# State-space mixing, routed experts, then top-k masked attention and a feed-forward layer

A Trainium2 kernel in raw Bass, and a series of changes to it. Each change is traced through the code, then its result is given.

The kernel runs three stages: a state-space scan with routing, a mixture of 64 experts, and attention with a feed-forward layer, each written as one instruction stream per engine. In `stage3` the outer loop runs over eight sequences, and `quads` walks 16 heads with four row tiles each. The tensor engine forms queries, scores, transposes and value products in PSUM banks (`bq_`, `bs`, `bp`, `by`), the vector engine applies rotary products, masks and normalises, the scalar engine takes exponents and copies, Pool adds the rotary halves, and the sync engine loads weights into `wqs`. Scores, masks and exponents run one head ahead of the values, and queries run two heads ahead. Counting semaphores order all of it; several start one or two ahead, so that a wait on a double-buffered slot names its user two steps back.

## The inputs

The reference program's inputs, by name, type and shape:

~~~text
L0_attn_x: float32 [8, 512, 256]
L0_attn_W_dt: float32 [256, 256]
L0_attn_b_dt: float32 [256]
L0_attn_W_B: float32 [256, 256]
L0_attn_W_C: float32 [256, 256]
L0_attn_A_log: float32 [256]
L0_attn_D_skip: float32 [256]
L0_ffn_router_weight: float32 [64, 256]
L0_ffn_gate_up_proj: float32 [64, 256, 192]
L0_ffn_down_proj: float32 [64, 96, 256]
L1_attn_Wq: float32 [256, 2048]
L1_attn_bq: float32 [2048]
L1_attn_Wkd: float32 [256, 64]
L1_attn_bkd: float32 [64]
L1_attn_Wku: float32 [64, 1024]
L1_attn_bku: float32 [1024]
L1_attn_Wo: float32 [2048, 256]
L1_attn_bo: float32 [256]
L1_ffn_gate_W_packed: int32 [2048, 128]
L1_ffn_gate_scales: float32 [2048, 8]
L1_ffn_up_W_packed: int32 [2048, 128]
L1_ffn_up_scales: float32 [2048, 8]
L1_ffn_down_W_packed: int32 [256, 1024]
L1_ffn_down_scales: float32 [256, 64]
~~~

## The kernel

This version passes the check below. Parts that the changes do not touch are left out, as marked.

~~~python
from contextlib import ExitStack
import numpy as np
import concourse.bass as bass
from concourse import mybir
F32 = mybir.dt.float32
BF16 = mybir.dt.bfloat16
F16 = mybir.dt.float16
I32 = mybir.dt.int32
ALU = mybir.AluOpType
ACT = mybir.ActivationFunctionType
AX = mybir.AxisListType
ds = bass.ds
P = 128
NB, S, D = 8, 512, 256
T = NB * S
TT = S // P
DC = D // P
EPS = 1e-5
NE, TOPK, CAP, FF = 64, 8, 128, 96
HI, LO = 16, 8
EG = NE // LO
ROW = D + NE
NCH = 2
NH, HD, NKV, LAT, SELD, SELK = 16, 128, 4, 64, 64, 64
G = NH // NKV
NEG = -1.0e30
GONE = -3.0e38
FN = 2048
FNC = FN // P
class Space:
    def __init__(self, nc, stack, stage=""):
        self.nc, self.stack, self.stage = nc, stack, stage
        self.sems = []
    def sb(self, name, shape, dt=F32):
        return self.stack.enter_context(self.nc.sbuf_tensor(name, shape, dt))
    def banks(self, name, n=1):
        return [self.stack.enter_context(self.nc.psum_tensor(f"{name}{i}", [P, 512], F32)) for i in range(n)]
    def sem(self, name):
        self.sems.append(self.nc.alloc_semaphore(name=self.stage + name))
        return self.sems[-1]
    def clear(self):
        self.nc.clear_and_free_semaphores(self.sems)
        self.nc.all_engine_barrier()
def stage1(nc, a, acc, xg, slots):
    xa = acc[0]
    with ExitStack() as st:
# ... lines 47 to 199 left out
        def one(ap):
            return ap.rearrange("o p t d -> (o p) t d")
        def first(n):
            return isinstance(n, int) and n == 1
        def last(n):
            return isinstance(n, int) and n == NB
        def seq(i, u):
            return i * 2 + u
        @block.sync
        def _(sy):
# ... lines 210 to 218 left out
            with sy.Fori(0, NB // 2) as i:
                for u in range(2):
                    sy.wait_ge(x_free, seq(i, u) + 1)
                    sy.dma_start(xb[:, u], one(x_v[ds(seq(i, u), 1)])).then_inc(x_in[u], 16)
            sy.wait_ge(blank_out, 16 * (NCH - 1))
        @block.gpsimd
        def _(po):
# ... lines 226 to 231 left out
            po.memset(same_hi[:], 1.0).then_inc(consts_pool, 1)
            po.iota(iota_hi[:], [[1, HI], [0, NE]], 0, 0, allow_small_or_imprecise_dtypes=True).then_inc(consts_pool, 1)
            po.iota(iota_lo[:], [[1, LO], [0, NE]], 0, 0, allow_small_or_imprecise_dtypes=True).then_inc(consts_pool, 1)
            po.iota(row1[:], [[0, 1]], 1, 1, allow_small_or_imprecise_dtypes=True).then_inc(consts_pool, 1)
            po.iota(tile_no[:], [[1, T // P]], 0, 0, allow_small_or_imprecise_dtypes=True).then_inc(consts_pool, 1)
            po.wait_ge(consts_pool, 9)
            po.affine_select(out=ident[:], in_=ident[:], compare_op=ALU.not_equal, fill=1.0, base=0,
# ... lines 239 to 246 left out
            def front(n, u, m):
                po.wait_ge(veps_done, n)
                po.tensor_tensor(rstd[:], veps[:], half_neg[:], ALU.pow).then_inc(rstd_done, 1)
                po.wait_ge(xn_done, n)
                po.wait_ge(x_in[u], m * 16)
                po.tensor_tensor(xd[:, u], xn[:, u], dskip[:].unsqueeze(1).broadcast_to([P, TT, D]),
                                 ALU.mult).then_inc(dx_done, 1)
                po.wait_ge(dx_done, n)
                po.tensor_tensor(xd[:, u], xd[:, u], xb[:, u], ALU.add).then_inc(xd_done, 1)
                po.wait_ge(xd_done, n)
                po.sem_inc(x_free, 1)
                if not first(n):
                    po.wait_ge(h_done, (n - 1) * DC)
                for c in range(DC):
                    po.wait_ge(ub_done, (n - 1) * DC + c + 1)
                    po.tensor_tensor(ux[:, c], ub[:, c], xnt[:, c], ALU.mult).then_inc(ux_done, 1)
            def back(n, u):
                po.wait_ge(veps2_done, n)
                po.tensor_tensor(rstd2[:], veps2[:], half_neg[:], ALU.pow).then_inc(rstd2_done, 1)
# ... lines 266 to 275 left out
        def _(ac):
            ac.wait_ge(consts_in, 16 * 7)
            ac.activation(a_exp[:], a_log[:], ACT.Exp).then_inc(aexp_done, 1)
            ac.wait_ge(aexp_done, 1)
            ac.mul(a_neg[:], a_exp[:], -1.0).then_inc(aneg_done, 1)
            ac.wait_ge(aneg_done, 1)
            def front(n, u, m):
                k = (n - 1) * DC
                if not first(n):
                    ac.wait_ge(ux_done, k)
                    ac.wait_ge(h_done, k)
                for c in range(DC):
                    ac.wait_ge(t_done, k + c + 1)
                    ac.copy(xnt[:, c], bank_t[c][:]).then_inc(xnt_done, 1)
                for c in range(DC):
                    ac.wait_ge(d_done, k + c + 1)
                    ac.activation(z[:, c], bank_d[c][:], ACT.Identity, bias=b_dt[:, c:c + 1]).then_inc(z_done, 1)
                for c in range(DC):
                    ac.wait_ge(z_done, k + c + 1)
                    ac.activation(az[:, c], z[:, c], ACT.Abs).then_inc(az_done, 1)
                for c in range(DC):
                    ac.wait_ge(az_done, k + c + 1)
                    ac.activation(ez[:, c], az[:, c], ACT.Exp, scale=-1.0).then_inc(ez_done, 1)
                for c in range(DC):
                    ac.wait_ge(ez_done, k + c + 1)
                    ac.activation(lz[:, c], ez[:, c], ACT.Ln, bias=1.0).then_inc(lz_done, 1)
                for c in range(DC):
                    ac.wait_ge(dt_done, k + c + 1)
                    ac.activation(abar[:, c], dt[:, c], ACT.Exp, scale=a_neg[:, c:c + 1]).then_inc(abar_done, 1)
            def back(n, u):
                for c in range(DC):
                    ac.wait_ge(t2_done, (n - 1) * DC + c + 1)
                    ac.copy(xn2t[:, c], bank_t[c][:]).then_inc(xn2t_done, 1)
                ac.wait_ge(ls_done, n)
                ac.activation(el[:], ls[:], ACT.Exp).then_inc(el_done, 1)
                ac.wait_ge(wts_done, n)
                ac.wait_ge(x1_done, n * 2)
                ac.dma_start(one(xg_v[ds(n - 1, 1)]), rows[:]).then_inc(rows_out, 16)
                ac.dma_start(one(xa_v[ds(n - 1, 1)]), x1[:]).then_inc(xa_out, 16)
            front(1, 0, 1)
            with ac.Fori(0, NB // 2 - 1) as i:
# ... lines 317 to 328 left out
            def front(n, u, m):
                k = (n - 1) * DC
                pe.wait_ge(xn_done, n)
                for c in range(DC):
                    for t in range(TT):
                        mm = pe.transpose(bank_t[c][:, t * P:(t + 1) * P], xn[:, u, t, c * P:(c + 1) * P], ident[:])
                    mm.then_inc(t_done, 1)
                pe.wait_ge(xnt_done, k + DC)
                if not first(n):
                    pe.wait_ge(z_done, k)
                    pe.wait_ge(ub_done, k)
                    pe.wait_ge(acc_free, n - 1)
                for w, banks, done in ((w_dt, bank_d, d_done), (w_b, bank_b, b_done)):
                    for m in range(DC):
                        for c in range(DC):
                            mm = pe.matmul(banks[m][:], w[:, c, m * P:(m + 1) * P], xnt[:, c],
                                           start=(c == 0), stop=(c == DC - 1))
                        mm.then_inc(done, 1)
# ... lines 347 to 405 left out
        def _(ve):
# ... lines 407 to 416 left out
            ve.tensor_reduce(same_e[:], ident[:].rearrange("p (h j) -> p j h", j=LO), AX.X, ALU.add).then_inc(same_done, 1)
            def alone(ve):
                ve.nop(nofuse=True)
            def norm(src, st_, mv_, ve_, rs_, dst, n, sems):
# ... lines 421 to 427 left out
                ve.wait_ge(s_mv, n * TT)
                ve.tensor_scalar(ve_[:], mv_[:, :, 1], EPS, None, ALU.add).then_inc(s_ve, 1)
                ve.wait_ge(s_rs, n)
                for t in range(TT):
                    ins = ve.tensor_scalar(dst(t), src(t), mv_[:, t, 0:1], rs_[:, t:t + 1], ALU.subtract, ALU.mult)
                ins.then_inc(s_out, 1)
            def front(n, u, m):
                k = (n - 1) * DC
                ve.wait_ge(x_in[u], m * 16)
                norm(lambda t: xb[:, u, t], stat, mv, veps, rstd, lambda t: xn[:, u, t], n,
                     (stat_done, mv_done, veps_done, rstd_done, xn_done))
                for c in range(DC):
                    ve.wait_ge(lz_done, k + c + 1)
                    ve.scalar_tensor_tensor(out=dt[:, c], in0=z[:, c], scalar=0.0, in1=lz[:, c],
                                            op0=ALU.max, op1=ALU.add).then_inc(dt_done, 1)
                for c in range(DC):
                    ve.wait_ge(dt_done, k + c + 1)
                    ve.wait_ge(b_done, k + c + 1)
                    ve.tensor_tensor(ub[:, c], bank_b[c][:], dt[:, c], ALU.mult).then_inc(ub_done, 1)
                for c in range(DC):
                    ve.wait_ge(ux_done, k + c + 1)
                    ve.wait_ge(abar_done, k + c + 1)
                    ve.tensor_tensor_scan(h[:, u, c], abar[:, c], ux[:, c], 0.0, ALU.mult, ALU.add).then_inc(h_done, 1)
            def back(n, u):
# ... lines 452 to 492 left out
                ve.sem_inc(q_free, 1)
                ve.tensor_scalar(qi[:], q0[:], 1023.0, None, ALU.add).then_inc(qi_done, 1)
                ve.wait_ge(bsum_done, n)
                ve.tensor_tensor(before_f[:], before_f[:], bsum[:], ALU.add).then_inc(beforef_done, 1)
                ve.wait_ge(qi_done, n)
                ve.tensor_scalar(qh[:], qi[:], 3, None, ALU.arith_shift_right).then_inc(qhl_done, 1)
                ve.tensor_scalar(ql[:], qi[:], LO - 1, None, ALU.bitwise_and).then_inc(qhl_done, 1)
                ve.wait_ge(beforef_done, n)
                ve.tensor_copy(before[:], before_f[:]).then_inc(before_done, 1)
# ... lines 502 to 505 left out
                for t in range(TT):
# ... lines 507 to 511 left out
                    ve.wait_ge(lo_done, m + 1)
                    ve.tensor_scalar(oh_v[:, t, 0], oh_lo[:], row1[:, 0:1], None, ALU.mult).then_inc(v_done, 1)
                    ve.tensor_scalar(oh_v[:, t, 1], oh_lo[:], tile_no[:, ds(m, 1)], None, ALU.mult).then_inc(v_done, 1)
                    ve.wait_ge(v_done, 2 * m + 2)
                for half in range(2):
# ... lines 517 to 554 left out
def stage2(nc, a, acc, xg, slots, wffn):
    R = 4
    PIECE = 3 * FN // NE
    with ExitStack() as st:
# ... lines 559 to 608 left out
        def known(e):
            return isinstance(e, int)
        def adds(i, j):
            return i * (R // NCH) + j // NCH
        def past(eng, sem_, value):
            if not known(value) or value > 0:
                eng.wait_ge(sem_, value)
# ... lines 616 to 624 left out
        def _(sy):
            def load(e, j):
                sy.dma_start(w_gu[:, j], gu_v[ds(e, 1)].rearrange("o p c f -> (o p) c f")).then_inc(w_in[j], 16)
                sy.dma_start(w_dn[0:FF, j], dn_v[ds(e, 1)].rearrange("o f d -> (o f) d")).then_inc(w_in[j], 16)
            for j in range(R):
                load(j, j)
# ... lines 631 to 659 left out
            def step(e, j, i):
                if not known(e) or e + R - 1 < NE:
                    gather(e + R - 1, (j + R - 1) % R)
                scatter(e, j, i)
# ... lines 664 to 668 left out
            def turned(e, j):
                ac.wait_ge(t_done, e + 1)
                ac.copy(xet[:, j % 2].rearrange("p c s -> p (c s)"), bank_t[j % 2][:, 0:DC * P]).then_inc(xet_done, 1)
            def gate(e, j):
                ac.wait_ge(gu_done, e + 1)
                ac.activation(sg[0:FF, j % 2], bank_g[j % 2][0:FF, 0:P], ACT.Silu).then_inc(sg_done, 1)
            def weigh(e, j):
                ac.wait_ge(y_done, e + 1)
                ac.activation(ys[:, j], bank_y[j % 2][:, 0:D], ACT.Copy, scale=xe[:, j, ds(e + D, 1)])\
                    .then_inc(ys_done, 1)
            def step(e, j, i):
                if not known(e) or e + 2 < NE:
                    turned(e + 2, j + 2)
                if not known(e) or e + 1 < NE:
                    gate(e + 1, j + 1)
                past(ac, added[j % NCH], (adds(i, j) - 1) * 16)
                weigh(e, j)
# ... lines 686 to 706 left out
            def down(e, j):
                pe.wait_ge(hh_done, e + 1)
                pe.matmul(bank_y[j % 2][:, 0:D], hh[0:FF, j % 2], w_dn[0:FF, j], start=True, stop=True)\
                    .then_inc(y_done, 1)
            def step(e, j, i):
                if not known(e) or e + 2 < NE:
                    turn(e + 2, j + 2, i + (j + 2) // R)
                if not known(e) or e + 1 < NE:
                    gate_up(e + 1, j + 1, i + (j + 1) // R)
                down(e, j)
# ... lines 717 to 721 left out
        def _(ve):
            def gather_index(e, j):
                ve.tensor_copy(gidx[:, j], slots[:, ds(e, 1), 0]).then_inc(gidx_done, 1)
            def scatter_index(e, j):
                ve.tensor_copy(sidx[:, j], slots[:, ds(e, 1), 1]).then_inc(sidx_done, 1)
            def hidden(e, j):
                ve.wait_ge(sg_done, e + 1)
                ve.tensor_tensor(hh[0:FF, j % 2], bank_g[j % 2][0:FF, P:2 * P], sg[0:FF, j % 2], ALU.mult)\
                    .then_inc(hh_done, 1)
            def dequantise(e):
                w = codes[:, ds(e * PIECE, PIECE)]
                ve.tensor_scalar(mag[:, 0], w, 7, None, ALU.bitwise_and).then_inc(mag_done, 1)
                ve.tensor_scalar(mag[:, 1], w, 4, 7, ALU.arith_shift_right, ALU.bitwise_and).then_inc(mag_done, 1)
                ve.tensor_scalar(sgn[:, 0], w, 8, None, ALU.bitwise_and).then_inc(mag_done, 1)
                ve.tensor_scalar(sgn[:, 1], w, 4, 8, ALU.arith_shift_right, ALU.bitwise_and).then_inc(mag_done, 1)
                ve.wait_ge(mag_done, e * 4 + 4)
# ... lines 738 to 752 left out
            def step(e, j, i):
                if not known(e) or e + 1 < NE:
                    hidden(e + 1, j + 1)
                if not known(e) or e + R - 1 < NE:
                    gather_index(e + R - 1, (j + R - 1) % R)
                past(ve, added[j % NCH], (adds(i, j) - 1) * 16)
                scatter_index(e, j)
                dequantise(e)
# ... lines 761 to 768 left out
def stage3(nc, a, acc, wffn, out):
    H2 = HD // 2
    QS = float(HD) ** -0.5
    AUG = LAT + 1
    WIDE = S + (TT - 1) * P
    with ExitStack() as st:
# ... lines 775 to 846 left out
        names = """w3_in c0 c3 wvt_done wvo_done ob_ready obias_done xs_done xt_done stat3 agg3 ve3 rs3 xn3_done xo_done
            t3_done xn3t_done kvd_done kvdt_done kvt_done kva_done qk_done qksel_done k_done krope_a krope_done kr_done
            q_done qrope_a qrope_done qr_done s_done ttr_done exp_done tp_done pte_done pv_done rec_done norm_done
            yt_done yte_done o_done x4_done stat4 agg4 ve4 rs4 xn4_done t4_done xn4t_done
            qst_done ms_done s0_done mx_done mr_done eq_done eo_done mask_done
            g_done u_done gelu_done inter_done dn_done fo_done out_done""".split()
        sems = {n: sem(n) for n in names}
        (w3_in, c0, c3, wvt_done, wvo_done, ob_ready, obias_done, xs_done, xt_done, stat3, agg3, ve3, rs3, xn3_done, xo_done,
         t3_done, xn3t_done, kvd_done, kvdt_done, kvt_done, kva_done, qk_done, qksel_done, k_done, krope_a,
         krope_done, kr_done, q_done, qrope_a, qrope_done, qr_done, s_done, ttr_done, exp_done, tp_done, pte_done,
         pv_done, rec_done, norm_done, yt_done, yte_done, o_done, x4_done, stat4, agg4, ve4, rs4, xn4_done,
         t4_done, xn4t_done, qst_done, ms_done, s0_done, mx_done, mr_done, eq_done, eo_done, mask_done,
         g_done, u_done, gelu_done, inter_done, dn_done, fo_done, out_done) = (sems[n] for n in names)
        x_in = [sem(f"x3_in{c}") for c in range(NCH)]
        wq_in = [sem(f"wq_in{j}") for j in range(4)]
        wst_in = [sem(f"wst_in{j}") for j in range(4)]
        acc_v = [x.rearrange("(b t p) d -> b p t d", t=TT, p=P) for x in acc]
        out_v = out.rearrange("b (t p) d -> b p t d", p=P)
        N_W = 16
        def one(ap):
            return ap.rearrange("o p t d -> (o p) t d")
        def quads(eng, step):
            with eng.Fori(0, 3) as g:
                for j in range(4):
                    step(g, j)
            for j in range(4):
                step(3, j)
        def alone(eng):
            eng.nop(nofuse=True)
        def following(g, j):
            return None if isinstance(g, int) and g == 3 and j == 3 else (g + (j + 1) // 4, (j + 1) % 4)
        def tiles():
            return [(o, TT - 1 - o) for o in range(TT)]
        block = nc.Block()
        block.__enter__()
        @block.sync
        def _(sy):
            for dst, src in ((wq[:], a["wq"].rearrange("(c p) n -> p c n", p=P)),
                             (wqsel[:], a["wqsel"].rearrange("(c p) n -> p c n", p=P)),
                             (wkd[:], a["L1_attn_Wkd"].rearrange("(c p) n -> p c n", p=P)),
                             (wkk[0:LAT], a["wkk"].rearrange("l (g n) -> l g n", g=NKV)),
                             (wksel[0:LAT], a["wksel"]),
                             (bq[:], a["bq"]), (bk[:], a["bk"]), (bkd[0:LAT], a["bkd"]),
                             (bqsel[0:SELD], a["bqsel"]), (bksel[0:SELD], a["bksel"]),
                             (rcos[:], a["rcos"]), (rsin[:], a["rsin"]),
                             (wo_sb, a["L1_attn_Wo"].rearrange("(h p) d -> p h d", p=P)),
# ... lines 893 to 895 left out
            def load_x(b):
                if not isinstance(b, int):
                    sy.wait_ge(xo_done, b)
                    sy.wait_ge(xn3_done, b)
                for c in range(NCH):
                    sy.dma_start(xin[c][:], one(acc_v[c][ds(b, 1)])).then_inc(x_in[c], 16)
            def stage_q(g, j):
                sy.dma_start(wqs[:, j], wq[:, :, ds((g * 4 + j) * HD, HD)]).then_inc(wq_in[j], 16)
            def stage_ffn(g, j):
                for w in range(2):
                    sy.dma_start(wst[:, j, w], wffn[:, :, ds(w * FN + (g * 4 + j) * P, P)]).then_inc(wst_in[j], 16)
            load_x(0)
            for j in range(4):
# ... lines 909 to 912 left out
            def sequence(b, more):
                if more:
                    load_x(b + 1)
                with sy.Fori(0, 3) as g:
                    for j in range(4):
                        sy.wait_ge(q_done, b * 16 + g * 4 + j + 1)
                        stage_q(g + 1, j)
                if more:
                    for j in range(4):
                        sy.wait_ge(q_done, b * 16 + 12 + j + 1)
                        stage_q(0, j)
                with sy.Fori(0, 3) as g:
                    for j in range(4):
                        sy.wait_ge(u_done, b * 16 + g * 4 + j + 1)
                        stage_ffn(g + 1, j)
                if more:
                    for j in range(4):
                        sy.wait_ge(u_done, b * 16 + 12 + j + 1)
                        stage_ffn(0, j)
                sy.wait_ge(fo_done, b * 2 + 2 + 2)
                sy.dma_start(one(out_v[ds(b, 1)]), ob[:]).then_inc(out_done, 16)
            with sy.Fori(0, NB - 1) as b:
                sequence(b, True)
# ... lines 936 to 938 left out
        def _(po):
# ... lines 940 to 955 left out
            def first_norm(b):
                po.wait_ge(ve3, b + 1)
                po.tensor_tensor(rstd3[:], veps3[:], half_neg[:], ALU.pow).then_inc(rs3, 1)
            def front(b):
                po.wait_ge(x4_done, b * 4 + 2)
                po.wait_ge(xs_done, b + 2)
                po.tensor_tensor(xo[:], xs[:], obias[:].unsqueeze(1).broadcast_to([P, TT, D]), ALU.add)\
                    .then_inc(xo_done, 1)
                for g in range(NKV):
                    po.wait_ge(krope_done, b * 4 + g + 1 + 2)
                    po.tensor_tensor(kr[:, g], ka[:], kb[:], ALU.add).then_inc(kr_done, 1)
            def rotate(b, g, j):
                c = g * 4 + j
                po.wait_ge(qrope_done, b * 16 + c + 1 + 2)
                po.tensor_tensor(qr[:, j], qa[:], qb[:], ALU.add).then_inc(qr_done, 1)
            def attention(b):
                with po.Fori(0, 4) as g:
                    for j in range(4):
                        rotate(b, g, j)
            def second_norm(b):
                po.wait_ge(ve4, b + 1)
                po.tensor_tensor(rstd4[:], veps4[:], half_neg[:], ALU.pow).then_inc(rs4, 1)
# ... lines 978 to 988 left out
        def _(ac):
            ac.sem_inc(exp_done, 2)
            ac.sem_inc(pte_done, 2)
            ac.sem_inc(yte_done, 2)
            ac.sem_inc(gelu_done, 2)
            ac.wait_ge(w3_in, 16 * N_W)
            for hp in range(NH // 2):
                ac.wait_ge(wvt_done, hp + 1)
                ac.copy(wvo[0:LAT, hp], bs[hp % 2][0:LAT, 0:D])
                ac.copy(wvo[LAT:P, hp], bs[hp % 2][0:LAT, D:2 * D]).then_inc(wvo_done, 1)
            def front(b):
                for c in range(DC):
                    ac.wait_ge(t3_done, b * 2 + c + 1)
                    ac.copy(xn3t[:, c], bq_[c][:]).then_inc(xn3t_done, 1)
            def front2(b):
                ac.wait_ge(kvd_done, b + 1)
                ac.activation(kvdt[0:LAT], by[0][0:LAT, :], ACT.Identity, bias=bkd[0:LAT]).then_inc(kvdt_done, 1)
                ac.wait_ge(qk_done, b + 1)
                ac.activation(qsel[0:SELD], bs[0][0:SELD, :], ACT.Identity, bias=bqsel[0:SELD]).then_inc(qksel_done, 1)
                ac.activation(ksel[0:SELD], bs[1][0:SELD, :], ACT.Identity, bias=bksel[0:SELD]).then_inc(qksel_done, 1)
                ac.wait_ge(kvt_done, b + 1)
                ac.copy(kva[:, :, 0:LAT], by[1][:, 0:TT * LAT].rearrange("p (t l) -> p t l", l=LAT)).then_inc(kva_done, 1)
            def select_query(b, i):
                ac.wait_ge(ms_done, b * 4 + i + 1)
                ac.wait_ge(qksel_done, b * 2 + 2)
                ac.copy(qst[0:SELD], qsel[0:SELD, ds(i * P, P)]).then_inc(qst_done, 1)
            def exponents(b, g, j, o):
                t = TT - 1 - o
                n = (t + 1) * P
                ac.wait_ge(ttr_done, (b * 16 + g * 4 + j) * 4 + o + 1 + 2)
                ac.activation(pr[:, t, 0:n], sm[:, o % 2, 0:n], ACT.Exp, bias=nm[:, o % 2], scale=-1.0)\
                    .then_inc(exp_done, 1)
            def head(b, g, j):
                k = (b * 16 + g * 4 + j) * 4
                for o, t in tiles():
                    n = (t + 1) * P
                    ac.wait_ge(tp_done, k + o + 1)
                    ac.wait_ge(pv_done, k + o + 1)
                    ac.copy(pt[:, o % 2, 0:n], bp[o % 2][:, 0:n]).then_inc(pte_done, 1)
                    if following(g, j):
                        exponents(b, *following(g, j), o)
            def turned(b):
                for t in range(TT):
                    for half in range(2):
                        ac.wait_ge(yt_done, b * 8 + t * 2 + half + 1)
                        ac.wait_ge(o_done, b * 4 + t + 1)
                        ac.copy(yt[:, t % 2, half * 4:half * 4 + 4].rearrange("p c q -> p (c q)"), bp[half][:])\
                            .then_inc(yte_done, 1)
            def turned4(b):
                for c in range(2):
                    ac.wait_ge(t4_done, b * 2 + c + 1)
                    ac.copy(xn4t[:, c], bp[c][:]).then_inc(xn4t_done, 1)
            def gelu(b, g, j):
                f = b * 16 + g * 4 + j
                ac.wait_ge(g_done, f + 1)
                ac.wait_ge(inter_done, f + 1)
                ac.activation(gl[:, j % 2], bq_[j % 2][:], ACT.Gelu_apprx_tanh).then_inc(gelu_done, 1)
            front(0)
            front2(0)
            with ac.Fori(0, TT) as i:
                select_query(0, i)
            def sequence(b, more):
                for o in range(TT):
                    exponents(b, 0, 0, o)
                quads(ac, lambda g, j: head(b, g, j))
                if more:
                    front(b + 1)
                turned(b)
                if more:
                    front2(b + 1)
                turned4(b)
                def chunk(g, j):
                    if j == 0 and more:
                        select_query(b + 1, g)
                    gelu(b, g, j)
                quads(ac, chunk)
            with ac.Fori(0, NB - 1) as b:
                sequence(b, True)
            sequence(NB - 1, False)
        @block.tensor
        def _(pe):
# ... lines 1070 to 1087 left out
            def front(b):
                pe.wait_ge(xn3_done, b + 1)
                for c in range(DC):
                    for t in range(TT):
                        mm = pe.transpose(bq_[c][:, t * P:(t + 1) * P], xn3[:, t, c * P:(c + 1) * P], ident[:])
                    mm.then_inc(t3_done, 1)
            def front2(b):
# ... lines 1095 to 1099 left out
                pe.wait_ge(x4_done, b * 4 + 2)
                alone(pe)
                for c in range(DC):
                    pe.matmul(bs[0][0:SELD, :], wqsel[:, c], xn3t[:, c], start=(c == 0), stop=(c == DC - 1))
                pe.wait_ge(kvdt_done, b + 1)
                alone(pe)
                pe.matmul(bs[1][0:SELD, :], wksel[0:LAT], kvdt[0:LAT], start=True, stop=True).then_inc(qk_done, 1)
                for t in range(TT):
                    mm = pe.transpose(by[1][:, t * LAT:(t + 1) * LAT], kvdt[0:LAT, t * P:(t + 1) * P], ident[0:LAT, 0:LAT])
                mm.then_inc(kvt_done, 1)
                for g in range(NKV):
                    pe.wait_ge(krope_done, b * 4 + g + 1)
                    alone(pe)
                    pe.matmul(bq_[g % 2][:], wkk[0:LAT, g], kvdt[0:LAT], start=True, stop=True).then_inc(k_done, 1)
            def select_scores(b, i):
                pe.wait_ge(qst_done, b * 4 + i + 1)
                pe.wait_ge(s0_done, b * 4 + i + 1)
                alone(pe)
                pe.matmul(bs[0][:], qst[0:SELD], ksel[0:SELD], start=True, stop=True).then_inc(ms_done, 1)
            def query(b, g, j):
                m = b * 16 + g * 4 + j
                pe.wait_ge(wq_in[j], (b * 4 + g) * 16 + 16)
                pe.wait_ge(qrope_done, m + 1)
                for c in range(DC):
                    mm = pe.matmul(bq_[j % 2][:], wqs[:, j, c], xn3t[:, c], start=(c == 0), stop=(c == DC - 1))
                mm.then_inc(q_done, 1)
            def scores(b, g, j, o):
                t = TT - 1 - o
                m = b * 16 + g * 4 + j
                n = (t + 1) * P
                if o == 0:
                    pe.wait_ge(qr_done, m + 1 + 1)
                pe.wait_ge(ttr_done, m * 4 + o + 1)
                pe.matmul(bs[o % 2][:, 0:n], qr[:, j, t * P:(t + 1) * P],
                          kr[:, ds(g, 1), 0:n].rearrange("p o n -> p (o n)"), start=True, stop=True)\
                    .then_inc(s_done, 1)
            def head(b, g, j):
                m = b * 16 + g * 4 + j
                k = m * 4
                def transpose(o, t):
                    pe.wait_ge(exp_done, k + o + 1 + 2)
                    pe.wait_ge(pte_done, k + o + 1)
                    for i in range(t + 1):
                        mm = pe.transpose(bp[o % 2][:, i * P:(i + 1) * P], pr[:, t, i * P:(i + 1) * P], ident[:])
                    mm.then_inc(tp_done, 1)
                def values(o, t):
                    if o == 0:
                        pe.wait_ge(norm_done, m + 1)
                    pe.wait_ge(pte_done, k + o + 1 + 2)
                    for i in range(t + 1):
                        mm = pe.matmul(by[j % 2][:, t * AUG:(t + 1) * AUG], pt[:, o % 2, i * P:(i + 1) * P], kva[:, i],
                                       start=(o == 0 and i == 0), stop=(i == t), skip_group_check=True)
                    mm.then_inc(pv_done, 1)
                for o, t in tiles():
                    transpose(o, t)
                    if following(g, j):
                        scores(b, *following(g, j), o)
                    if o > 0:
                        values(*tiles()[o - 1])
                    if o == 1 and not (isinstance(g, int) and g == 3 and j >= 2):
                        query(b, g + (j + 2) // 4, (j + 2) % 4)
                values(*tiles()[TT - 1])
            def output(b):
                pe.wait_ge(norm_done, b * 16 + 16 + 2)
                def turn(t):
                    for half in range(2):
                        pe.wait_ge(yte_done, b * 8 + t * 2 + half + 1)
                        for c in range(4):
                            hp = half * 4 + c
                            mm = pe.transpose(bp[half][:, c * P:(c + 1) * P],
                                              ym[:, t, hp * 2:hp * 2 + 2].rearrange("p h l -> p (h l)"), ident[:])
                        mm.then_inc(yt_done, 1)
                def project(t):
                    pe.wait_ge(yte_done, b * 8 + t * 2 + 2 + 2)
                    pe.wait_ge(x4_done, b * 4 + t + 1)
                    for hp in range(NH // 2):
                        mm = pe.matmul(bs[t % 2][:, 0:D], yt[:, t % 2, hp], wvo[:, hp], start=(hp == 0),
                                       stop=(hp == NH // 2 - 1))
                    mm.then_inc(o_done, 1)
                turn(0)
                for t in range(1, TT):
                    turn(t)
                    project(t - 1)
                project(TT - 1)
# ... lines 1184 to 1201 left out
            def down(b, g, j):
# ... lines 1203 to 1205 left out
                for t in range(TT):
                    mm = pe.matmul(bp[t // 2][:, (t % 2) * D:(t % 2 + 1) * D], it[:, j % 2, t * P:(t + 1) * P],
                                   wffn[:, j % 2, ds(at, D)], start=False, stop=False, skip_group_check=True)
                mm.then_inc(dn_done, 1)
            pe.wait_ge(obias_done, 1)
            front(0)
            front2(0)
            with pe.Fori(0, TT) as i:
                select_scores(0, i)
            def sequence(b, more):
                alone(pe)
                pe.wait_ge(kr_done, b * 4 + 4 + 1)
                pe.wait_ge(kva_done, b + 1)
                pe.wait_ge(s0_done, b * 4 + 4 + 1)
                query(b, 0, 0)
                query(b, 0, 1)
                pe.wait_ge(fo_done, b * 2 + 2)
                alone(pe)
                for o in range(TT):
                    scores(b, 0, 0, o)
                quads(pe, lambda g, j: head(b, g, j))
                if more:
                    front(b + 1)
                output(b)
                if more:
                    front2(b + 1)
                turn4(b)
                if more:
                    pe.wait_ge(krope_done, b * 4 + 4 + 4 + 2)
                    pe.wait_ge(qksel_done, b * 2 + 4)
                    pe.wait_ge(kva_done, b + 2)
                gate_up(b, 0, 0)
                def chunk(g, j):
                    if j == 0 and more:
                        select_scores(b + 1, g)
                    if not (isinstance(g, int) and g == 3 and j == 3):
                        gate_up(b, g + (j + 1) // 4, (j + 1) % 4)
                    down(b, g, j)
                quads(pe, chunk)
            with pe.Fori(0, NB - 1) as b:
                sequence(b, True)
            sequence(NB - 1, False)
        @block.vector
        def _(ve):
# ... lines 1250 to 1279 left out
            def first_norm(b):
                ve.wait_ge(agg3, b * 4 + 4)
                ve.tensor_scalar(veps3[:], mv3[:, :, 1], EPS, None, ALU.add).then_inc(ve3, 1)
                ve.wait_ge(rs3, b + 1)
                for t in range(TT):
                    ins = ve.tensor_scalar(xn3[:, t], xs[:, t], mv3[:, t, 0:1], rstd3[:, t:t + 1], ALU.subtract, ALU.mult)
                ins.then_inc(xn3_done, 1)
            def rotary(src, bias, ta, tb, done_a, done, n):
                ve.scalar_tensor_tensor(out=ta[:], in0=src[:], scalar=bias(0, P), in1=rcos[:], op0=ALU.add, op1=ALU.mult)\
                    .then_inc(done_a, 1)
                ve.scalar_tensor_tensor(out=tb[H2:P], in0=src[0:H2], scalar=bias(0, H2), in1=rsin[0:H2], op0=ALU.add,
                                        op1=ALU.mult).then_inc(done_a, 1)
                ve.scalar_tensor_tensor(out=tb[0:H2], in0=src[H2:P], scalar=bias(H2, P), in1=rsin[H2:P], op0=ALU.add,
                                        op1=ALU.mult).then_inc(done, 1)
            def keys(b):
                for g in range(NKV):
                    n = b * 4 + g
                    ve.wait_ge(k_done, n + 1)
                    ve.wait_ge(kr_done, n + 1)
                    rotary(bq_[g % 2], lambda lo, hi: bk[lo:hi, g:g + 1], ka, kb, krope_a, krope_done, n)
            def query(b, g, j):
                n = b * 16 + g * 4 + j
                ve.wait_ge(q_done, n + 1)
                ve.wait_ge(qr_done, n + 1)
                rotary(bq_[j % 2], lambda lo, hi: bq[lo:hi, ds(g * 4 + j, 1)], qa, qb, qrope_a, qrope_done, n)
            def masked(b, g, j, o):
                k = (b * 16 + g * 4 + j) * 4
                t = TT - 1 - o
                n = (t + 1) * P
                ve.wait_ge(s_done, k + o + 1)
                ve.wait_ge(exp_done, k + o + 1)
                alone(ve)
                ve.tensor_tensor_reduce(sm[:, o % 2, 0:n], bs[o % 2][:, 0:n], mask[:, t, 0:n], -QS, 3.0e38,
                                        ALU.add, ALU.min, nm[:, o % 2]).then_inc(ttr_done, 1)
            def head(b, g, j):
                m = b * 16 + g * 4 + j
                k = m * 4
                for o in range(TT):
                    if following(g, j):
                        masked(b, *following(g, j), o)
                    if o == 1 and not (isinstance(g, int) and g == 3 and j >= 2):
                        query(b, g + (j + 2) // 4, (j + 2) % 4)
                ve.wait_ge(pv_done, k + 4 + 2)
                y = by[j % 2][:, 0:TT * AUG].rearrange("p (t l) -> p t l", l=AUG)
                ve.wait_ge(norm_done, m + 2)
                ve.reciprocal(rec[:], y[:, :, LAT]).then_inc(rec_done, 1)
                ve.wait_ge(rec_done, m + 1)
                ve.tensor_tensor(ym[:, :, ds(g * 4 + j, 1)].rearrange("p t o l -> p t (o l)"), y[:, :, 0:LAT],
                                 rec[:].unsqueeze(2).broadcast_to([P, TT, LAT]), ALU.mult).then_inc(norm_done, 1)
            def residual(b):
                ve.wait_ge(xo_done, b + 1)
                for t in range(TT):
                    ve.wait_ge(o_done, b * 4 + t + 1 + 2)
                    ve.tensor_tensor(x4[:, t], bs[t % 2][:, 0:D], xo[:, t], ALU.add).then_inc(x4_done, 1)
                for t in range(TT):
                    ve.wait_ge(x4_done, b * 4 + t + 1 + 2)
                    ve.bn_stats(bnbuf4[:, t], x4[:, t]).then_inc(stat4, 1)
                for t in range(TT):
                    ve.wait_ge(stat4, b * 4 + t + 1)
                    alone(ve)
                    ve.bn_aggr(mv4[:, t], bnbuf4[:, t]).then_inc(agg4, 1)
                ve.wait_ge(agg4, b * 4 + 4)
                ve.tensor_scalar(veps4[:], mv4[:, :, 1], EPS, None, ALU.add).then_inc(ve4, 1)
                ve.wait_ge(rs4, b + 1)
                ve.wait_ge(out_done, b * 16 + 16)
# ... lines 1345 to 1347 left out
            def select_start(b, i):
                ve.wait_ge(ms_done, b * 4 + i + 1 + 1)
                ve.tensor_tensor(s0[:], bs[0][:], causal[:, ds((TT - 1) * P - i * P, S)], ALU.add).then_inc(s0_done, 1)
            def select_round(b, i, r):
                n = (b * 4 + i) * (SELK // 8) + r
# ... lines 1353 to 1362 left out
            def select_end(b, i):
# ... lines 1364 to 1366 left out
                ve.wait_ge(eq_done, n)
                ve.tensor_tensor(eo, eq, offdiag[:, ds((TT - 1) * P - i * P, S)], ALU.mult).then_inc(eo_done, 1)
                ve.wait_ge(eo_done, n)
                ve.tensor_tensor(mask[:, ds(i, 1)].rearrange("p o n -> p (o n)"), eo,
                                 causal[:, ds((TT - 1) * P - i * P, S)], ALU.add).then_inc(mask_done, 1)
            def hidden(b, g, j):
                f = b * 16 + g * 4 + j
                ve.wait_ge(u_done, f + 1)
                ve.wait_ge(gelu_done, f + 1 + 2)
                ve.wait_ge(dn_done, f + 1)
                ve.tensor_tensor(it[:, j % 2], by[j % 2][:], gl[:, j % 2], ALU.mult).then_inc(inter_done, 1)
            for t in range(TT):
                sum_stats(0, t)
            first_norm(0)
            keys(0)
            with ve.Fori(0, TT) as i:
                select_start(0, i)
                for r in range(SELK // 8):
                    select_round(0, i, r)
                select_end(0, i)
            def sequence(b, more):
                ve.wait_ge(mask_done, b * 4 + 4)
                query(b, 0, 0)
                query(b, 0, 1)
                for o in range(TT):
                    masked(b, 0, 0, o)
                def step(g, j):
                    head(b, g, j)
                    if more and isinstance(g, int):
                        sum_stats(b + 1, j)
                quads(ve, step)
                if more:
                    first_norm(b + 1)
                residual(b)
                if more:
                    keys(b + 1)
                def chunk(g, j):
                    if j == 0 and more:
                        select_start(b + 1, g)
                    hidden(b, g, j)
                    if more:
                        for r in range(j * 2, j * 2 + 2):
                            select_round(b + 1, g, r)
                        if j == 3:
                            select_end(b + 1, g)
                quads(ve, chunk)
                ve.wait_ge(dn_done, b * 16 + 16 + 2)
                ve.wait_ge(out_done, b * 16 + 16)
                for half in range(2):
                    t0 = half * 2
                    ve.tensor_tensor(ob[:, t0:t0 + 2].rearrange("p t d -> p (t d)"), bp[half][:],
                                     x4[:, t0:t0 + 2].rearrange("p t d -> p (t d)"), ALU.add).then_inc(fo_done, 1)
# ... lines 1419 to 1462 left out
def program(nc, a, out):
    acc = [nc.dram_tensor(f"acc{c}", (T, D), F32, kind="Internal").ap() for c in range(NCH)]
    xg = nc.dram_tensor("rows_for_experts", (T, ROW), F32, kind="Internal").ap()
# ... lines 1466 to 1472 left out
def kernel(**inputs):
# ... lines 1474 to 1477 left out
    a = {n: nc.dram_tensor(f"in_{n}", v.shape, mybir.dt.from_np(v.dtype), kind="ExternalInput").ap()
         for n, v in arrays.items()}
    out = nc.dram_tensor("out", (NB, S, D), F32, kind="ExternalOutput").ap()
# ... lines 1481 to 1484 left out
~~~

## The check

Each version is built for the chip and then run in the instruction-level simulator with its race detector on. The run must end, and the outputs must be finite and agree with the reference within bounds. A version can fail by a data race (a PSUM bank conflict among them), a semaphore race, a deadlock, NaN or inf, wrong values, a read of memory that it has not written, or a refusal by the build. The simulator fills memory that was never written with NaN and refuses most reads of bytes that still belong to an earlier tile.

## Change 1, to the kernel above

~~~diff
--- before.py
+++ after.py
@@ -1150,14 +1150,14 @@
                         mm = pe.matmul(by[j % 2][:, t * AUG:(t + 1) * AUG], pt[:, o % 2, i * P:(i + 1) * P], kva[:, i],
                                        start=(o == 0 and i == 0), stop=(i == t), skip_group_check=True)
                     mm.then_inc(pv_done, 1)
+                if not (isinstance(g, int) and g == 3 and j >= 2):
+                    query(b, g + (j + 2) // 4, (j + 2) % 4)
                 for o, t in tiles():
                     transpose(o, t)
                     if following(g, j):
                         scores(b, *following(g, j), o)
                     if o > 0:
                         values(*tiles()[o - 1])
-                    if o == 1 and not (isinstance(g, int) and g == 3 and j >= 2):
-                        query(b, g + (j + 2) // 4, (j + 2) % 4)
                 values(*tiles()[TT - 1])
             def output(b):
                 pe.wait_ge(norm_done, b * 16 + 16 + 2)
@@ -1314,11 +1314,11 @@
             def head(b, g, j):
                 m = b * 16 + g * 4 + j
                 k = m * 4
+                if not (isinstance(g, int) and g == 3 and j >= 2):
+                    query(b, g + (j + 2) // 4, (j + 2) % 4)
                 for o in range(TT):
                     if following(g, j):
                         masked(b, *following(g, j), o)
-                    if o == 1 and not (isinstance(g, int) and g == 3 and j >= 2):
-                        query(b, g + (j + 2) // 4, (j + 2) % 4)
                 ve.wait_ge(pv_done, k + 4 + 2)
                 y = by[j % 2][:, 0:TT * AUG].rearrange("p (t l) -> p t l", l=AUG)
                 ve.wait_ge(norm_done, m + 2)
~~~

The change moves the call of `query` for the head two ahead from the second tile to the start of `head`, on the tensor and vector engines alike. Two things are to be checked: whether each wait inside the earlier `query` is met by work that stands before it on the other engines, and whether `bq_[j % 2]` and `qr[:, j]` are rewritten only after their last reads.

In head m the tensor engine's `query` serves head m+2 and waits for `qrope_done` at m+3. That counter starts two ahead, as the `+ 1 + 2` in `rotate` implies, so m+3 stands for the rotary of head m. The vector engine issues that rotary at the start of its head m-2. It needs `q_done` at m+1, posted as tensor head m-2 opened, and `qr_done` at m+1, the rotation of head m-1. Nothing in this chain lies behind tensor head m. The vector engine's own wait, `q_done` at m+3, needs tensor head m-1 finished, and the last `scores` there need only `masked` calls of vector head m-1.

The wait at m+3 also covers the previous read of `bq_[j % 2]`, two heads back. `qr[:, j]` has four slots, so head m+2 reuses that of head m-2. Its `scores` stood in tensor head m-3, ahead of the `query` matmuls that release the rotary and then `rotate`. The Trainium skill's TensorE page states that matmuls complete in program order, so those reads are over.

Verdict: it passes the check.

Result: the version passed the check.

## Change 2, on top of change 1

~~~diff
--- before.py
+++ after.py
@@ -1025,8 +1025,10 @@
                     ac.wait_ge(tp_done, k + o + 1)
                     ac.wait_ge(pv_done, k + o + 1)
                     ac.copy(pt[:, o % 2, 0:n], bp[o % 2][:, 0:n]).then_inc(pte_done, 1)
-                    if following(g, j):
-                        exponents(b, *following(g, j), o)
+                    if o > 0 and following(g, j):
+                        exponents(b, *following(g, j), o - 1)
+                if following(g, j):
+                    exponents(b, *following(g, j), TT - 1)
             def turned(b):
                 for t in range(TT):
                     for half in range(2):
~~~

The change delays each of the next head's `exponents` by one tile on the scalar engine, with the last one issued after the loop. Two things are to be checked: whether each `pt` copy waits only for `tp_done` and `pv_done` counts reachable without a later `exponents`, and whether `masked` rewrites `sm[:, o % 2]` and `nm[:, o % 2]` only after `exponents` has read them.

Write k = 4m. Transpose o of head m waits for `exp_done` at k+o+3, the exponent of its own tile. All four of those stand on the scalar queue before the first copy of head m, the last at the end of head m-1. Copy o also waits for `pv_done` at k+o+1, which is `values` o-2. What now stands directly before copy o, from o = 2 on, is the next head's exponent o-2. It needs `masked` o-2, hence the next head's `scores` o-2, which the tensor engine issues right after transpose o-2. No copy needs an exponent behind it.

`masked` o of the next head waits for `exp_done` at k+4+o+1. `ac.sem_inc(exp_done, 2)` supplies two, so k+o+3 exponents must have run, the last being tile o-2 of that head, the previous user of `sm[:, o % 2]` and `nm[:, o % 2]`. Later issue only lengthens that wait. `pr[:, t]` holds as well: copy o-1 awaited `tp_done` for the transpose that read it, before exponent o-1 overwrites it.

Verdict: it passes the check.

Result: the version passed the check.

## Change 3, to the kernel above

~~~diff
--- before.py
+++ after.py
@@ -1150,6 +1150,8 @@
                         mm = pe.matmul(by[j % 2][:, t * AUG:(t + 1) * AUG], pt[:, o % 2, i * P:(i + 1) * P], kva[:, i],
                                        start=(o == 0 and i == 0), stop=(i == t), skip_group_check=True)
                     mm.then_inc(pv_done, 1)
+                if not (isinstance(g, int) and g == 3 and j >= 2):
+                    query(b, g + (j + 2) // 4, (j + 2) % 4)
                 for o, t in tiles():
                     transpose(o, t)
                     if following(g, j):
~~~

The change adds a call of `query` at the start of the tensor engine's `head` and keeps the call at the second tile. Two things are to be checked: whether `q_done` rises by the count per head that the vector engine's `query` and the `stage_q` loads expect, and whether `bq_[j % 2]` is written only while no `rotary` reads it.

In `sequence` the calls for heads 0 and 1 bring `q_done` to 2. In head 0 the added call is `query` for head 2 and brings it to 3. The sync engine waits for `q_done` at `b * 16 + g * 4 + j + 1`, which for g = 0 and j = 2 is 3; `stage_q(g + 1, j)` then overwrites `wqs[:, 2]` with head 6's weights and takes `wq_in[2]` from 16 to 32. The kept call comes at `o == 1`, again for head 2, and waits for `wq_in[2]` at 16 only. Its matmuls read `wqs[:, 2]` with nothing ordering them against that load.

`bq_[0]` is faulty too. The rotary of head 2 is released by `q_done` at 3, the first call, while the second call's `qrope_done` wait at 3 covers only the rotary of head 0. The load is met first: it is released before head 0's first transpose, whereas that rotary stands behind `masked` for tile 1, whose scores come later. The second call races on the weights.

Verdict: it fails with a data race.

Result: the version failed with a data race.

~~~text
RaceCondition: Single-core race (core 0)
READ(wqs) without proper synchronization with prior op WRITE(wqs) that updates s3_wq_in2 to 32, but this READ only waited on s3_wq_in2 >= 16 since its last clear or decrement (1 increments before that are not counted). The prior op is SDMA packets on HWDGE queue of SP (qSPDynamicHW) engines 0,1,2,3,4,5,6,7,8,9,10,11,12,13,14,15 (#187 on engine 0).
Prior Instruction I-2757 :  SP DMACopy out=[dt.float32@wqs_set+512:[[1024, 128], [128, 2], [1, 128]]] in=[dt.float32@wq_set:R[SP_tmp_2755][[4096, 128], [2048, 2], [1, 128]]] queue=qSPDynamicHW mode=Copy oob_is_err=True cce_op=AluOpType.bypass single_packet=False ant_dge_precooked=False  update:S[s3_wq_in2]+=16
[cut]
~~~

## Change 4, to the kernel above

~~~diff
--- before.py
+++ after.py
@@ -1321,7 +1321,6 @@
                         query(b, g + (j + 2) // 4, (j + 2) % 4)
                 ve.wait_ge(pv_done, k + 4 + 2)
                 y = by[j % 2][:, 0:TT * AUG].rearrange("p (t l) -> p t l", l=AUG)
-                ve.wait_ge(norm_done, m + 2)
                 ve.reciprocal(rec[:], y[:, :, LAT]).then_inc(rec_done, 1)
                 ve.wait_ge(rec_done, m + 1)
                 ve.tensor_tensor(ym[:, :, ds(g * 4 + j, 1)].rearrange("p t o l -> p t (o l)"), y[:, :, 0:LAT],
~~~

The change removes the vector engine's wait for `norm_done` before `reciprocal` in `head`. Two things are to be checked: whether the previous head's multiply is known to have read `rec` before `reciprocal` rewrites it, and whether the chain from `ttr_done` through `scores` to `pv_done` gives that order in every head, the last of a sequence included.

`rec` is a single buffer, last read by the multiply that posts `norm_done`. After the change `reciprocal` of head m waits only for `pv_done` at 4m+6, and issue order on the vector queue is no proof that multiply m-1 has finished reading.

Where a next head exists, a chain remains. Tensor head m issues `scores` for tile 2 of head m+1 after `ttr_done` shows `masked` tile 0 of head m+1, which the vector engine issues behind multiply m-1. `values` 1 to 3 follow on the tensor engine and post the awaited count. For g = 3 and j = 3 `following` returns `None`, so neither `scores` nor `masked` is issued.

In `sequence(NB - 1, False)` the `sum_stats` call falls away too. There `pv_done` of head 127 rests on `masked` calls issued in vector head 126, before that head's multiply. The `norm_done` wait in `values`, 128 with a start of two, reaches only head 125. `reciprocal` of head 127 rewrites `rec` unordered against multiply 126.

Verdict: it fails with a data race.

Result: the version failed with a data race.

~~~text
RaceCondition: Single-core race (core 0)
WRITE(rec) without proper synchronization with prior op READ(rec) which is DVE instruction #4245, but this WRITE is only synchronized with DVE instructions through #4244.
Prior Instruction I-7181 : DVE TensorTensor wait:S[s3_rec_done]>=127 out=[dt.float32@ym_set+896:[[4096, 128], [1024, 4], [1, 64]]] in=[dt.float32@bank3_y0_set:[[512, 128], [65, 4], [1, 64]], dt.float32@rec_set:[[4, 128], [1, 4], [0, 64]]] op=AluOpType.mult  update:S[s3_norm_done]++1
Current Instruction I-7183 : DVE Reciprocal wait:S[s3_pv_done]>=514 out=[dt.float32@rec_set:[[4, 128], [1, 4]]] in=[dt.float32@bank3_y1_set+64:[[512, 128], [65, 4]]]  update:S[s3_rec_done]++1
~~~

## Change 5, on top of change 1

~~~diff
--- before.py
+++ after.py
@@ -1314,11 +1314,11 @@
             def head(b, g, j):
                 m = b * 16 + g * 4 + j
                 k = m * 4
-                if not (isinstance(g, int) and g == 3 and j >= 2):
-                    query(b, g + (j + 2) // 4, (j + 2) % 4)
                 for o in range(TT):
                     if following(g, j):
                         masked(b, *following(g, j), o)
+                    if o == 1 and not (isinstance(g, int) and g == 3 and j >= 2):
+                        query(b, g + (j + 2) // 4, (j + 2) % 4)
                 ve.wait_ge(pv_done, k + 4 + 2)
                 y = by[j % 2][:, 0:TT * AUG].rearrange("p (t l) -> p t l", l=AUG)
                 ve.wait_ge(norm_done, m + 2)
~~~

The change moves the vector engine's `query` back to the second tile of `head`, while the tensor engine's stays at the start. Two things are to be checked: whether the tensor engine's wait on `qrope_done` is met by a `rotary` that does not depend on its later work, and whether `bq_[j % 2]` keeps each head's queries until `rotary` has read them.

Tensor head m opens with `query` for head m+2 and waits for `qrope_done` at m+3; with its start of two this is the rotary of head m. The vector engine now issues that rotary in its head m-2, behind `masked` tiles 0 and 1 of head m-1. Those need `scores` issued in tensor head m-2 and exponents of head m-2 issued in scalar head m-3. The rotary itself needs `q_done` at m+1, posted as tensor head m-2 opened, and `qr_done` at m+1, the rotation of head m-1. Every link stands before tensor head m, so no circle closes.

Heads m and m+2 share `bq_[j % 2]`. The rotary of head m+2 reads it after `q_done` at m+3, in vector head m. The next write is `query` for head m+4, opening tensor head m+2, and it waits for `qrope_done` at m+5, which counts the rotary of head m+2. At the end of a sequence both engines skip `query` for g = 3 and j >= 2, so the counts stay equal.

Verdict: it passes the check.

Result: the version passed the check.

## Change 6, on top of change 5

~~~diff
--- before.py
+++ after.py
@@ -1136,6 +1136,15 @@
             def head(b, g, j):
                 m = b * 16 + g * 4 + j
                 k = m * 4
+                pe.wait_ge(qr_done, m + 1 + 1)
+                for o, t in tiles():
+                    n = (t + 1) * P
+                    pe.wait_ge(ttr_done, k + o + 1)
+                    pe.matmul(bs[o % 2][:, 0:n], qr[:, j, t * P:(t + 1) * P],
+                              kr[:, ds(g, 1), 0:n].rearrange("p o n -> p (o n)"), start=True, stop=True)\
+                        .then_inc(s_done, 1)
+                if not (isinstance(g, int) and g == 3 and j >= 2):
+                    query(b, g + (j + 2) // 4, (j + 2) % 4)
                 def transpose(o, t):
                     pe.wait_ge(exp_done, k + o + 1 + 2)
                     pe.wait_ge(pte_done, k + o + 1)
@@ -1150,14 +1159,10 @@
                         mm = pe.matmul(by[j % 2][:, t * AUG:(t + 1) * AUG], pt[:, o % 2, i * P:(i + 1) * P], kva[:, i],
                                        start=(o == 0 and i == 0), stop=(i == t), skip_group_check=True)
                     mm.then_inc(pv_done, 1)
-                if not (isinstance(g, int) and g == 3 and j >= 2):
-                    query(b, g + (j + 2) // 4, (j + 2) % 4)
-                for o, t in tiles():
-                    transpose(o, t)
-                    if following(g, j):
-                        scores(b, *following(g, j), o)
-                    if o > 0:
-                        values(*tiles()[o - 1])
+                transpose(*tiles()[0])
+                for o in range(1, TT):
+                    transpose(*tiles()[o])
+                    values(*tiles()[o - 1])
                 values(*tiles()[TT - 1])
             def output(b):
                 pe.wait_ge(norm_done, b * 16 + 16 + 2)
~~~

The change makes the tensor engine compute a head's scores inside that head, while `sequence` still issues `scores` for head zero and the other engines keep their order. Two things are to be checked: whether each `s_done` count that `masked` awaits stands for the head and tile it masks, and whether `ttr_done` keeps `bs[o % 2]` from being rewritten before `masked` reads it.

`sequence` issues four `scores` for head 0, taking `s_done` to 4, and the vector engine masks head 0 on counts 1 to 4. The new loop opens tensor head 0 with the same four matmuls from `qr[:, 0]`, taking `s_done` to 8. Vector head 0 runs `masked` for head 1 on counts 5 to 8, so it would mask head 0's scores a second time. That fault comes second, since those counts are posted by the repeated matmuls themselves.

`bs[0]` carries tiles 0 and 2. `ttr_done` starts two ahead, so `masked` of tile 2 posts 5. In `sequence` the `scores` of tiles 2 and 3 waited for 3 and 4, which prove the reduces of tiles 0 and 1. The repeated matmul at o = 0 waits for k+o+1 = 1, long passed, and `qr_done` concerns only rotations. Its write of 512 columns into `bs[0]` is unordered against the vector engine's read of tile 2's 256 columns there. The Trainium skill's PSUM page makes such simultaneous use of one bank and quadrant a collision that corrupts the read.

Verdict: it fails with a data race.

Result: the version failed with a data race.

~~~text
PsumBankConflict: PSUM bank conflict (core 0): PE WRITE(bank3_s0) and the earlier DVE READ(bank3_s0) both use PSUM bank 2, partitions 0-31, and nothing orders them: the earlier instruction is DVE instruction #1586 and engine PE is only synchronized with DVE instructions through #1585. Two engines may not access one 2048-byte PSUM bank within the same 32-partition quadrant at the same time, reads included and whether or not their bytes overlap (here partitions 0-127 on DVE and 0-127 on PE): the bank is one single-ported RAM per partition and the hardware does not arbitrate. On trn2 the NEFF runs to completion and NRT reports TRAINIUM_NC_ERROR_TYPE_PSUM_COLLISION (NRT_EXEC_COMPLETED_WITH_ERR, code 1004), a colliding read can return corrupted data and a colliding Activation or DVE write is mostly dropped; measured for every pairing of a PE write, an Activation read or write and a DVE read or write in one block, clean across quadrants and across banks. Order the two with a semaphore wait, or put them on different banks. (neuron-cc's scheduler fences such pairs, in a pass concourse does not run; Tile serializes the accesses to each PSUM bank.)
[cut]
~~~
